# A change to a kernel

A Trainium2 kernel in Tile for eight cores. Each change is traced through the code before it is run; then its result is given, and at the end why.

## The inputs

From the reference program:

~~~python
kernel_name = 'mk_prb_d2_jaxref_r8_631ba5'
~~~

The reference program's inputs, by name, type and shape, before any split over the cores:

~~~text
L0_attn_x: bfloat16 [2, 1024, 128]
L0_attn_Wq: bfloat16 [128, 128]
L0_attn_bq: bfloat16 [128]
L0_attn_Wk: bfloat16 [128, 128]
L0_attn_bk: bfloat16 [128]
L0_attn_Wv: bfloat16 [128, 128]
L0_attn_bv: bfloat16 [128]
L0_attn_Wo: bfloat16 [128, 128]
L0_attn_bo: bfloat16 [128]
L0_ffn_Wr: bfloat16 [8, 128]
L0_ffn_W1: bfloat16 [8, 128, 512]
L0_ffn_b1: bfloat16 [8, 512]
L0_ffn_W2: bfloat16 [8, 512, 128]
L0_ffn_b2: bfloat16 [8, 128]
L1_attn_Wq: bfloat16 [1024, 128]
L1_attn_Wk: bfloat16 [256, 128]
L1_attn_Wv: bfloat16 [256, 128]
L1_attn_Wo: bfloat16 [128, 1024]
L1_ffn_W_in: bfloat16 [2040, 128]
L1_ffn_b_in: bfloat16 [2040]
L1_ffn_W_out: bfloat16 [128, 2040]
~~~

## The kernel

This version passes the check below. Parts that the changes do not touch are left out, as marked.

~~~python
import math
from contextlib import ExitStack
import numpy as np
from concourse import bass, mybir
F32 = mybir.dt.float32
BF = mybir.dt.bfloat16
I16 = mybir.dt.int16
U16 = mybir.dt.uint16
U8 = mybir.dt.uint8
A = mybir.AluOpType
AF = mybir.ActivationFunctionType
AX = mybir.AxisListType
ds = bass.ds
GRP = [list(range(8))]
HS = ("core_b", "hbm")
NCOUNT = 5
LIM0 = 80.0
LIM1 = 100.0
ASET = "natural_log_exp_and_others"
WAVES = [(7, 4), (6, 5), (3, 2), (1, 0)]
ACT_TILES = (2, 2, 4, 4)
POS = {n: n % 4 for n in range(8)}
VC = (0, 8, 16, 24)
ORDER = [
# ... lines 25 to 29 left out
CT = 60.0
BITS = 128.0 / math.log(2.0)
SHIFT = 20.0
# ... lines 33 to 46 left out
def _norm_ppf(p):
    lo, hi = -8.0, 8.0
    for _ in range(80):
        m = 0.5 * (lo + hi)
        if 0.5 * (1.0 + math.erf(m / math.sqrt(2.0))) < p:
            lo = m
        else:
            hi = m
    return 0.5 * (lo + hi)
def _tables():
    S, DH = 1024, 64
# ... lines 58 to 77 left out
def kernel(tc, ins, outs):
    nc = tc.nc
    V, S, G, T, SY = nc.vector, nc.scalar, nc.gpsimd, nc.tensor, nc.sync
# ... lines 81 to 86 left out
    with ExitStack() as st:
        cp = st.enter_context(tc.tile_pool(name="cp", bufs=1))
        ps0 = ExitStack()
        lp = ps0.enter_context(tc.tile_pool(name="lp", bufs=1))
        wk0 = ps0.enter_context(tc.tile_pool(name="wk0", bufs=2))
        ps = ps0.enter_context(tc.tile_pool(name="ps", bufs=1, space=bass.MemoryType.PSUM))
        def big(name="big"):
            return ps.tile([128, 1024], F32, name=name, tag="big", bufs=2)
        def cntp(name="cnt"):
            return ps.tile([128, 512], F32, name=name, tag="cnt", bufs=2)
        def tpp(name="tp"):
            return ps.tile([128, 8, 128], BF, name=name, tag="tp", bufs=1)
        def pvp(name="pv"):
            return ps.tile([128, 512], F32, name=name, tag="pv", bufs=1)
        man = ExitStack()
        after = None
# ... lines 103 to 108 left out
        xb = lp.tile([128, 8, 128], BF, name="xb")
        xo = lp.tile([128, 2, 128], BF, name="xo")
        SY.dma_start(out=xo[:], in_=x[0, ds(jj * 256, 256), :].rearrange("(n p) d -> p n d", p=128))
        SY.dma_start(out=xb[:], in_=x[0].rearrange("(n p) d -> p n d", p=128))
        wr = lp.tile([8, 128], BF, name="wr")
        S.dma_start(out=wr[:], in_=ins["L0_ffn_Wr"][:, :])
        b1 = lp.tile([8, 512], BF, name="b1")
        S.dma_start(out=b1[:], in_=ins["L0_ffn_b1"][:, :])
        wqkv = lp.tile([96, 128], BF, name="wqkv")
        S.dma_start(out=wqkv[0:32], in_=ins["L0_attn_Wq"][:, :])
        S.dma_start(out=wqkv[32:64], in_=ins["L0_attn_Wk"][:, :])
        S.dma_start(out=wqkv[64:96], in_=ins["L0_attn_Wv"][:, :])
        ident = cp.tile([128, 128], BF, name="ident")
        G.dma_start(out=ident[:], in_=id_d[:, :])
        tri = cp.tile([128, 128], BF, name="tri")
        G.dma_start(out=tri[:], in_=tri_d[:, :])
        w1 = lp.tile([128, 8, 512], BF, name="w1")
        w2 = lp.tile([128, 8, 4, 128], BF, name="w2")
        brow = lp.tile([1, 3, 128], BF, name="brow")
        V.memset(brow[:], 0.0)
        b2 = lp.tile([9, 128], BF, name="b2")
        for q4 in range(4):
            eq = slice(2 * q4, 2 * q4 + 2)
            SY.dma_start(out=w1[:, eq], in_=ins["L0_ffn_W1"][eq].rearrange("e d h -> d e h"))
            SY.dma_start(out=w2[:, eq], in_=ins["L0_ffn_W2"][eq].rearrange("e (c p) d -> p e c d", p=128))
# ... lines 134 to 142 left out
        wo0 = lp.tile([128, 128], BF, name="wo0")
        SY.dma_start(out=wo0[:], in_=ins["L0_attn_Wo"][:, :])
        wq1 = lp.tile([128, 2, 128], BF, name="wq1")
        SY.dma_start(out=wq1[:], in_=ins["L1_attn_Wq"][:, :].rearrange("(c p) d -> p c d", p=128))
        wkv1 = lp.tile([128, 128], BF, name="wkv1")
        SY.dma_start(out=wkv1[0:64], in_=ins["L1_attn_Wk"][:, :])
        SY.dma_start(out=wkv1[64:128], in_=ins["L1_attn_Wv"][:, :])
        wo1 = lp.tile([128, 256], BF, name="wo1")
        SY.dma_start(out=wo1[:], in_=ins["L1_attn_Wo"][:, :])
        zt = cp.tile([128, 4, 4, 8], F32, name="zt")
        SY.dma_start(out=zt[:], in_=zt_d[:, :, :, :])
        win = lp.tile([128, 16, 128], BF, name="win")
        SY.dma_start(out=win[:, 0:15, :], in_=ins["L1_ffn_W_in"][0:1920, :].rearrange("(n p) d -> p n d", p=128))
        SY.dma_start(out=win[0:120, 15, :], in_=ins["L1_ffn_W_in"][1920:2040, :])
        wout = cp.tile([128, 2040], BF, name="wout")
        SY.dma_start(out=wout[:], in_=ins["L1_ffn_W_out"][:, :])
        ones = cp.tile([1, 128], BF, name="ones")
        V.memset(ones[:], 1.0)
        ones2 = cp.tile([2, 128], BF, name="ones2")
        V.memset(ones2[:], 1.0)
        onec = cp.tile([128, 1], BF, name="onec")
        V.memset(onec[:], 1.0)
        mhalf = cp.tile([128, 1], F32, name="mhalf")
        V.memset(mhalf[:], -0.5)
        epsb = cp.tile([128, 1], F32, name="epsb")
        V.memset(epsb[:], 1e-5)
        shb = cp.tile([128, 1], F32, name="shb")
        V.memset(shb[:], -SHIFT)
        wpad = lp.tile([128, 2, 128], BF, name="wpad")
        V.memset(wpad[:], 0.0)
        vaug = lp.tile([128, 8, 4, 9], BF, name="vaug")
        V.memset(vaug[:], 1.0)
        cT = lp.tile([9, 256], BF, name="cT")
        V.memset(cT[:], 1.0)
        kTm = lp.tile([128, 4, 1024], BF, name="kTm")
        G.memset(kTm[:], 0.0)
        sel4 = lp.tile([128, 4], BF, name="sel4")
        G.memset(sel4[:], 0.0)
        for h in range(4):
            G.memset(sel4[32 * h : 32 * h + 8, h : h + 1], 1.0)
        sel2 = cp.tile([128, 2], BF, name="sel2")
        G.memset(sel2[:], 0.0)
        G.memset(sel2[0:64, 0:1], 1.0)
        G.memset(sel2[64:128, 1:2], 1.0)
        gm = cp.tile([128, 8, 130], BF, name="gm")
        G.memset(gm[:], 0.0)
        negm = cp.tile([128, 128], BF, name="negm")
        G.tensor_scalar(negm[:], tri[:], -1.0, 3.0e30, A.add, A.mult)
        cs = cp.tile([128, 2, 1024], BF, name="cs")
        G.dma_start(out=cs[:], in_=cs_d[:, :, :])
        def ln_stats(srcs, n, tag):
            mv = cp.tile([128, n, 2], F32, name="mv" + tag)
            for k, s in enumerate(srcs):
                bs = wk0.tile([128, 6], F32, name="bs" + tag, tag="bs", bufs=4)
                V.bn_stats(bs[:], s)
                V.bn_aggr(mv[:, k, :], bs[:])
            rstd = cp.tile([128, n], F32, name="rstd" + tag)
            S.activation(rstd[:], mv[:, :, 1], AF.Ln, bias=epsb[:])
            S.activation(rstd[:], rstd[:], AF.Exp, scale=-0.5)
            return mv, rstd
        def hilo(dst_f, dst_hl, src, mv, rs):
            for k in range(2):
                V.tensor_scalar(dst_f[:, k, :], src[:, k, :], mv[:, k, 0:1], rs[:, k : k + 1], A.subtract, A.mult)
            V.tensor_copy(dst_hl[:, 0], dst_f[:])
            V.tensor_tensor(dst_hl[:, 1], dst_f[:], dst_hl[:, 0], A.subtract)
        def score_scale(qn, kn, base, limit, tpf, cntf, tag):
            mx = cp.tile([128, 2], BF, name="mx" + tag)
            V.tensor_reduce(mx[:, 0:1], qn, AX.X, A.max)
            V.tensor_reduce(mx[:, 1:2], kn, AX.X, A.max)
            tp = tpf()
            T.transpose(tp[0:2, 0, :], mx[:], ident[:])
            m1 = cp.tile([2, 1], F32, name="m1" + tag)
            V.tensor_reduce(m1[:], tp[0:2, 0, :], AX.X, A.max)
            dg = cp.tile([2, 2], BF, name="dg" + tag)
            V.tensor_scalar(dg[:], ident[0:2, 0:2], m1[:], None, A.mult)
            pb = cntf()
            T.matmul(pb[:, 0:2], ones2[:], dg[:], start=True, stop=True)
            pr = cp.tile([128, 2], F32, name="pr" + tag)
            V.tensor_copy(pr[:], pb[:, 0:2])
            pq = cp.tile([128, 1], F32, name="pq" + tag)
            V.tensor_scalar(pq[:], pr[:, 0:1], pr[:, 1:2], 1e-12, A.mult, A.max)
            fl = cp.tile([128, 1], F32, name="fl" + tag)
            V.tensor_scalar(fl[:], pq[:], (limit / base) ** 2, None, A.is_gt)
            sc = cp.tile([128, 1], F32, name="sc" + tag)
            G.tensor_tensor(sc[:], pq[:], mhalf[:], A.pow)
            V.tensor_scalar(sc[:], sc[:], limit, base, A.mult, A.min)
            return sc, fl
        mvo, rso = ln_stats([xo[:, k, :] for k in range(2)], 2, "o")
        xof = lp.tile([128, 2, 128], F32, name="xof")
        xohl = lp.tile([128, 2, 2, 128], BF, name="xohl")
        xoT = lp.tile([128, 2, 256], BF, name="xoT")
        wrT = lp.tile([128, 8], BF, name="wrT")
        comb = lp.tile([128, 2, 8], F32, name="comb")
        combb = lp.tile([128, 2, 8], BF, name="combb")
        b1T = lp.tile([128, 4, 8], F32, name="b1T")
        tp = tpp()
        T.transpose(tp[:, 0, 0:8], wr[:], ident[0:8, 0:8])
        for m in range(4):
# ... lines 241 to 243 left out
        hilo(xof, xohl, xo, mvo, rso)
        tp = tpp()
        for v in range(2):
            for k in range(2):
# ... lines 248 to 253 left out
        m8 = lp.tile([128, 2, 8], F32, name="m8")
        ex = lp.tile([128, 2, 8], F32, name="ex")
        mk = lp.tile([128, 2, 8], F32, name="mk")
        nm = lp.tile([128, 2], F32, name="nm")
        sm = lp.tile([128, 2], F32, name="sm")
        for k in range(2):
            V.max(m8[:, k, :], lg[:, 8 * k : 8 * k + 8])
        V.tensor_scalar(nm[:], m8[:, :, 0], -1.0, None, A.mult)
        for k in range(2):
            S.activation(ex[:, k, :], lg[:, 8 * k : 8 * k + 8], AF.Exp, bias=nm[:, k : k + 1], accum_out=sm[:, k : k + 1])
        V.reciprocal(sm[:], sm[:])
        for k in range(2):
            V.tensor_scalar(mk[:, k, :], lg[:, 8 * k : 8 * k + 8], m8[:, k, 1:2], sm[:, k : k + 1], A.is_ge, A.mult)
        V.tensor_tensor(comb[:], mk[:], ex[:], A.mult)
        V.tensor_copy(combb[:], comb[:])
        tp = tpp()
# ... lines 270 to 273 left out
        mine = lp.tile([128, 256], BF, name="mine")
        mineb = lp.tile([128, 256], BF, name="mineb")
        yacc = lp.tile([128, 2, 128], F32, name="yacc")
        S.preload_act_table(AF.Gelu)
        def expert(e):
            ph = big("hT")
            for m in range(4):
                o = ph[:, 256 * m : 256 * m + 256]
                T.matmul(o, w1[:, e, 128 * m : 128 * m + 128], xoT[:, 0, :], start=True, stop=True)
            hT = wk0.tile([128, 4, 256], BF, name="hT", tag="hT")
            for m in range(4):
                S.activation(hT[:, m, :], ph[:, 256 * m : 256 * m + 256], AF.Gelu, bias=b1T[:, m, e : e + 1])
            return hT
# ... lines 287 to 307 left out
        xn = lp.tile([128, 8, 128], BF, name="xn")
        xnT = lp.tile([128, 1024], BF, name="xnT")
        wvT = lp.tile([128, 32], BF, name="wvT")
        qkT = lp.tile([128, 2, 1024], BF, name="qkT")
        bcol = lp.tile([128, 2], F32, name="bcol")
        bvb = lp.tile([128, 32], F32, name="bvb")
        qsq = lp.tile([128, 2, 1024], BF, name="qsq")
# ... lines 315 to 335 left out
        def prep_b(n, c):
            cl = slice(512 * c, 512 * c + 512)
            pq = pvp("pq")
            T.matmul(pq[:], wpad[:, n, :], xnT[:, cl], start=True, stop=True)
            V.tensor_scalar(qkT[:, n, cl], pq[:], bcol[:, n : n + 1], None, A.add)
            G.tensor_tensor(qsq[:, n, cl], qkT[:, n, cl], qkT[:, n, cl], A.mult)
            if n == 1:
                for h in range(4):
                    hp = slice(32 * h, 32 * h + 8)
                    V.tensor_copy(kTm[hp, h, cl], qkT[hp, 1, cl])
        def prep_c():
            pvv = pvp()
            for k in range(8):
                T.matmul(pvv[:, 32 * k : 32 * k + 32], xnT[:, 128 * k : 128 * k + 128], wvT[:], start=True, stop=True)
            V.tensor_tensor(
                vaug[:, :, :, 0:8],
                pvv[:, 0:256].rearrange("p (n h e) -> p n h e", h=4, e=8),
                bvb[:].rearrange("p (h e) -> p h e", e=8).unsqueeze(1).broadcast_to([128, 8, 4, 8]),
                A.add,
            )
        def prep_d():
            pn = pvp("pn")
            for n in range(2):
                for k in range(8):
                    T.matmul(
                        pn[:, 32 * n + 4 * k : 32 * n + 4 * k + 4], qsq[:, n, 128 * k : 128 * k + 128], sel4[:], start=True, stop=True
                    )
            return score_scale(pn[:, 0:32], pn[:, 32:64], 1.0 / math.sqrt(8.0), LIM0, tpp, pvp, "a")
        wo0T = cp.tile([128, 128], BF, name="wo0T")
        wq1T = cp.tile([128, 256], BF, name="wq1T")
        wq1R = cp.tile([128, 256], BF, name="wq1R")
        wk1T = cp.tile([128, 128], BF, name="wk1T")
        wk1R = cp.tile([128, 128], BF, name="wk1R")
        wv1T = cp.tile([128, 64], BF, name="wv1T")
        wo1T = cp.tile([128, 2, 128], BF, name="wo1T")
# ... lines 371 to 408 left out
        everym = lp.tile([128, 8, 256], BF, name="everym")
# ... lines 410 to 413 left out
        def norm0(h, pv):
            pvr = pv[:, 0:72].rearrange("p (i e) -> p i e", e=9)
            rec = wk0.tile([128, 8, 1], F32, name="rec0", tag="rec0")
            V.reciprocal(rec[:], pvr[:, :, 8:9])
            V.tensor_tensor(
                mineb[:].rearrange("p (i h e) -> p i h e", h=4, e=8)[:, :, h, :],
                pvr[:, :, 0:8],
                rec[:].broadcast_to([128, 8, 8]),
                A.mult,
            )
        def pv0(h, pts):
            pv = pvp()
            for i in range(8):
                for j in range(i + 1):
                    T.matmul(
                        pv[:, 9 * i : 9 * i + 9],
                        pts[j][:, 128 * (i - j) : 128 * (i - j) + 128],
                        vaug[:, j, h, :],
                        start=(j == 0),
                        stop=(j == i),
                    )
            norm0(h, pv)
        winT = cp.tile([128, 16, 128], BF, name="winT")
        woutT = cp.tile([128, 16, 128], BF, name="woutT")
        winTf = winT[:].rearrange("p a b -> p (a b)")
        winLo = cp.tile([128, 2040], BF, name="winLo")
# ... lines 440 to 452 left out
        def prep_wout():
            for c in range(2):
                tp = tpp()
                for k in range(8):
                    n = c * 8 + k
                    w = 120 if n == 15 else 128
                    T.transpose(tp[0:w, k, :], wout[:, 128 * n : 128 * n + w], ident[:])
                if c == 0:
                    V.tensor_copy(woutT[:, 0:8, :], tp[:])
                else:
                    V.tensor_copy(woutT[:, 8:15, :], tp[:, 0:7, :])
                    V.tensor_copy(woutT[0:120, 15, :], tp[0:120, 7, :])
        prev = None
        for h in range(4):
            pts = []
            for j in range(8):
# ... lines 469 to 481 left out
                pt = wk0.tile([128, n], BF, name="pt%d" % j, tag="pt%d" % j)
# ... lines 483 to 491 left out
        f0 = cp.tile([1, 1], mybir.dt.int32, name="f0")
        V.tensor_copy(f0[:], fl0[0:1, :])
        r0 = nc.values_load(f0[0:1, 0:1])
        with tc.If(r0 > 0, preferred_fallthrough_block=False):
            for h in range(4):
                pv = pvp("pvs")
                for i in range(8):
                    N = 128 * (i + 1)
                    sp = big("sS")
                    for c in range(0, N, 512):
                        w = min(512, N - c)
                        last = c + w == N
                        T.matmul(
                            sp[:, c : c + w], qkT[:, 0, 128 * i : 128 * i + 128], kTm[:, h, c : c + w],
                            start=True, stop=not last, skip_group_check=True,
                        )
                        if last:
                            T.matmul(sp[:, N - 128 : N], negm[:], ident[:], start=False, stop=True, skip_group_check=True)
                    nx = wk0.tile([128, 1], F32, name="nx", tag="nx")
                    V.tensor_reduce(nx[:], sp[:, 0:N], AX.X, A.max)
                    V.tensor_scalar(nx[:], nx[:], -1.0 / math.sqrt(8.0), None, A.mult)
                    p = wk0.tile([128, 1024], BF, name="ps0", tag="pt0")
                    S.activation(p[:, 0:N], sp[:, 0:N], AF.Exp, scale=1.0 / math.sqrt(8.0), bias=nx[:])
                    tp = tpp()
                    for j in range(i + 1):
                        T.transpose(tp[:, j, :], p[:, 128 * j : 128 * j + 128], ident[:])
                    pT = wk0.tile([128, 8, 128], BF, name="psT", tag="hT")
                    V.tensor_copy(pT[:, 0 : i + 1, :], tp[:, 0 : i + 1, :])
                    for j in range(i + 1):
                        T.matmul(pv[:, 9 * i : 9 * i + 9], pT[:, j, :], vaug[:, j, h, :], start=(j == 0), stop=(j == i))
                norm0(h, pv)
        every = lp.tile([128, 8, 256], BF, name="every")
# ... lines 524 to 527 left out
        moe4 = lp.tile([128, 4, 2, 128], BF, name="moe4")
        V.tensor_copy(moe4[:].rearrange("p r k d -> p r (k d)"), everym[:, ds(bb * 4, 4), :])
        att4 = lp.tile([128, 8, 4, 32], BF, name="att4")
# ... lines 531 to 534 left out
        attT = lp.tile([128, 8, 128], BF, name="attT")
        tp = tpp()
        for k in range(8):
            T.transpose(tp[:, k, :], att4[:, k].rearrange("p r e -> p (r e)"), ident[:])
# ... lines 539 to 541 left out
        for q in range(2):
            T.matmul(x1p[:, 512 * q : 512 * q + 512], ident[:], xb[:, 4 * q : 4 * q + 4, :], start=True, stop=False, skip_group_check=True)
            T.matmul(
                x1p[:, 512 * q : 512 * q + 512], ident[:], moe4[:, 2 * q : 2 * q + 2], start=False, stop=False, skip_group_check=True
            )
        for k in range(8):
            T.matmul(x1p[:, 128 * k : 128 * k + 128], attT[:, k, :], wo0T[:], start=False, stop=True, skip_group_check=True)
        x1 = x1p[:].rearrange("p (k d) -> p k d", d=128)
        mv1, rs1 = ln_stats([x1[:, k, :] for k in range(8)], 8, "1")
        xn1 = lp.tile([128, 8, 128], BF, name="xn1")
        nb1 = lp.tile([128, 8], F32, name="nb1")
        V.scalar_tensor_tensor(nb1[:], mv1[:, :, 0], -1.0, rs1[:], A.mult, A.mult)
        for k in range(8):
            if k > 3:
                S.activation(xn1[:, k, :], x1[:, k, :], AF.Identity, bias=nb1[:, k : k + 1], scale=rs1[:, k : k + 1])
            else:
                V.tensor_scalar(xn1[:, k, :], x1[:, k, :], mv1[:, k, 0:1], rs1[:, k : k + 1], A.subtract, A.mult)
        x1o = cp.tile([128, 2, 128], F32, name="x1o")
        V.tensor_copy(x1o[:], x1[:, ds(jj * 2, 2), :])
        mvo1 = cp.tile([128, 2, 2], F32, name="mvo1")
        rso1 = cp.tile([128, 2], F32, name="rso1")
        V.tensor_copy(mvo1[:], mv1[:, ds(jj * 2, 2), :])
        V.tensor_copy(rso1[:], rs1[:, ds(jj * 2, 2)])
        xn1T = cp.tile([128, 1024], BF, name="xn1T")
        tp = tpp()
        for k in range(8):
            T.transpose(tp[:, k, :], xn1[:, k, :], ident[:])
        V.tensor_copy(xn1T[:], tp[:].rearrange("p a b -> p (a b)"))
        ps0.close()
        l1 = st.enter_context(tc.tile_pool(name="l1", bufs=1))
        wk = st.enter_context(tc.tile_pool(name="wk", bufs=2))
        ps = st.enter_context(tc.tile_pool(name="ps1", bufs=1, space=bass.MemoryType.PSUM))
        def sps(name="s1"):
            return ps.tile([128, 512], F32, name=name, tag="s1", bufs=2)
        def cntp(name="cnt", par=0):
            return ps.tile([128, 512], F32, name=name, tag="cn%d" % (par % 2), bufs=1)
        def tpp(name="tp"):
            return ps.tile([128, 8, 128], BF, name=name, tag="tp1", bufs=2)
        def pvp(name="pv"):
            return ps.tile([128, 512], F32, name=name, tag="pv1", bufs=2)
        S.preload_act_table(AF.Silu)
        qT = l1.tile([128, 2, 1024], BF, name="qT")
        kT = l1.tile([128, 1024], BF, name="kT")
        xn1o = l1.tile([128, 2, 128], F32, name="xn1o")
        x1hl = l1.tile([128, 2, 2, 128], BF, name="x1hl")
        x1oT = l1.tile([128, 2, 256], BF, name="x1oT")
        acts = [l1.tile([128, 8, 255], BF, name="act%d" % k) for k in range(2)]
        hilo(xn1o, x1hl, x1o, mvo1, rso1)
        tp = tpp()
        for v in range(2):
            for k in range(2):
# ... lines 593 to 595 left out
        def ffn_1(n):
            k, n0 = n // 4, 510 * (n % 4)
            pf = pvp("ff")
            T.matmul(pf[:, 0:510], x1oT[:, 0, 128 * k : 128 * k + 128], winTf[:, n0 : n0 + 510], start=True, stop=False)
            T.matmul(pf[:, 0:510], x1oT[:, 1, 128 * k : 128 * k + 128], winLo[:, n0 : n0 + 510], start=False, stop=True)
            S.activation(acts[k][:].rearrange("p t n -> p (t n)")[:, n0 : n0 + 510], pf[:, 0:510], AF.Silu)
        sq1 = l1.tile([128, 3, 1024], BF, name="sq1")
        ffq = list(range(8))
        for m, (wa, wb, dst) in enumerate((
            (wk1T[:], wk1R[:], kT[:]),
            (wq1T[:, 0:128], wq1R[:, 0:128], qT[:, 0, :]),
            (wq1T[:, 128:256], wq1R[:, 128:256], qT[:, 1, :]),
        )):
            for c in range(2):
                cl = slice(512 * c, 512 * c + 512)
                parts = []
                for n, w in enumerate((wa, wb)):
                    p = sps("proj")
                    T.matmul(p[:], w, xn1T[:, cl], start=True, stop=True)
                    pe = wk.tile([128, 512], BF, name="ropee", tag="ropee", bufs=4)
                    S.copy(pe[:], p[:])
                    if n == 0:
                        G.tensor_tensor(sq1[:, m, cl], pe[:], pe[:], A.mult)
                    r = wk.tile([128, 512], BF, name="ropep", tag="ropep", bufs=4)
                    V.tensor_tensor(r[:], pe[:], cs[:, n, cl], A.mult)
                    parts.append(r)
                V.tensor_tensor(dst[:, cl], parts[0][:], parts[1][:], A.add)
                for _ in range((0, 1, 1, 2, 2, 2)[2 * m + c]):
                    ffn_1(ffq.pop(0))
        v1 = l1.tile([128, 8, 65], BF, name="v1")
        G.memset(v1[:], 1.0)
        pvv = cntp()
        for k in range(8):
            T.matmul(pvv[:, 64 * k : 64 * k + 64], xn1T[:, 128 * k : 128 * k + 128], wv1T[:], start=True, stop=True)
        V.tensor_copy(v1[:, :, 0:64], pvv[:].rearrange("p (n e) -> p n e", e=64))
        TT_ = l1.tile([128, 4, 2, 8], F32, name="TT_")
        TL_ = l1.tile([128, 4, 2, 8], F32, name="TL_")
        TH_ = l1.tile([128, 4, 2, 8], F32, name="TH_")
        def moments():
            ktok = l1.tile([128, 8, 129], BF, name="ktok")
            G.memset(ktok[:, :, 128:129], 8.0)
            tp = tpp()
            for k in range(8):
                T.transpose(tp[:, k, :], kT[:, 128 * k : 128 * k + 128], ident[:])
            V.tensor_copy(ktok[:, :, 0:128], tp[:])
            for i0, i1 in ((4, 8), (0, 4)):
                pg = pvp("pg")
                for i in range(i0, i1):
                    o = pg[:, 65 * (i - i0) : 65 * (i - i0) + 65]
                    for j in range(i + 1):
                        T.matmul(o, ktok[:, j, 0:128], ktok[:, j, 64:129], start=(j == 0), stop=(j == i))
                for t in range(2):
                    hp = slice(64 * t, 64 * t + 64)
                    pgr = pg[hp, 0 : 65 * (i1 - i0)].rearrange("p (i e) -> p i e", e=65)
                    V.tensor_copy(gm[hp, i0:i1, 64 * t : 64 * t + 64], pgr[:, :, 0:64])
                    V.tensor_copy(gm[hp, i0:i1, 128 + t], pgr[:, :, 64])
            m2 = l1.tile([128, 4, 8], F32, name="m2")
            mu = l1.tile([128, 4, 8], F32, name="mu")
            mm = l1.tile([128, 4, 8], F32, name="mm")
            pm = pvp("pm")
            pmu = pm[:, 0:32].rearrange("p (w t) -> p w t", w=4)
            pm2 = pm[:, 32:64].rearrange("p (w t) -> p w t", w=4)
            for w in range(4):
                yt = cntp("yt", w)
                for g, i in enumerate(WAVES[w]):
                    T.matmul(
                        yt[:, 256 * g : 256 * g + 256], gm[:, i, 0:128], qT[:, :, 128 * i : 128 * i + 128], start=True, stop=True
                    )
                zz = wk.tile([128, 2, 2, 128], BF, name="zz", tag="zz")
                for g, i in enumerate(WAVES[w]):
                    V.tensor_tensor(
                        zz[:, g],
                        yt[:, 256 * g : 256 * g + 256].rearrange("p (u q) -> p u q", u=2),
                        qT[:, :, 128 * i : 128 * i + 128],
                        A.mult,
                    )
                for g, i in enumerate(WAVES[w]):
                    for u in range(2):
                        t0 = 4 * g + 2 * u
                        T.matmul(
                            pmu[:, w, t0 : t0 + 2], qT[:, u, 128 * i : 128 * i + 128], gm[:, i, 128:130],
                            start=True, stop=True, skip_group_check=True,
                        )
                        T.matmul(pm2[:, w, t0 : t0 + 2], zz[:, g, u, :], sel2[:], start=True, stop=True, skip_group_check=True)
            V.tensor_tensor(mu[:], pmu, zt[:, :, 2, :], A.mult)
            V.tensor_tensor(m2[:], pm2, zt[:, :, 2, :], A.mult)
            V.tensor_tensor(mm[:], mu[:], mu[:], A.mult)
            V.tensor_tensor(m2[:], m2[:], mm[:], A.subtract)
            V.tensor_scalar(m2[:], m2[:], 1e-12, None, A.max)
            S.activation(m2[:], m2[:], AF.Ln)
            S.activation(m2[:], m2[:], AF.Exp, scale=0.5)
            V.tensor_scalar(mu[:], mu[:], BITS, 16256.0 - 5.5 - SHIFT * BITS, A.mult, A.add)
            V.tensor_tensor(mm[:], m2[:], zt[:, :, 0, :], A.mult)
# ... lines 689 to 694 left out
        def score_range():
            pn = cntp("pn", 1)
            for k in range(8):
                kc = slice(128 * k, 128 * k + 128)
                T.matmul(pn[:, 32 + k : 33 + k], sq1[0:64, 0, kc], sel2[0:64, 0:1], start=True, stop=True)
                for u in range(2):
                    T.matmul(pn[:, 4 * k + 2 * u : 4 * k + 2 * u + 2], sq1[:, 1 + u, kc], sel2[:], start=True, stop=True)
            return score_scale(pn[:, 0:32], pn[:, 32:40], 0.125, LIM1, tpp, pvp, "b")
        mone = l1.tile([128, 8], F32, name="mone")
        G.memset(mone[:], -1.0)
        UE = V
        iot = l1.tile([128, 9], F32, name="iot")
        for r in range(9):
            G.memset(iot[:, r : r + 1], float(r))
        viol = l1.tile([128, 36], F32, name="viol")
        G.memset(viol[:], 0.0)
        sA = l1.tile([128, 6, 128], BF, name="sA")
        sB = l1.tile([128, 4, 128], BF, name="sB")
        W = []
        for w in range(4):
            d = {}
            d["TL"], d["TH"], d["TT"] = TL_[:, w], TH_[:, w], TT_[:, w]
            d["cand"] = l1.tile([128, 8, 9], F32, name="cand%d" % w)
            G.memset(d["cand"][:, :, 0:1], 65536.0)
            d["thr"] = l1.tile([128, 8], F32, name="thr%d" % w)
            d["e"] = [
                l1.tile([128, 4, 128 * (i + 1)], BF, name="e%d" % i)
                for i in WAVES[w]
            ]
            W.append(d)
        def stage_a(w):
            d = W[w]
            for g, i in enumerate(WAVES[w]):
                N = 128 * (i + 1)
                e = d["e"][g]
                for h in range(4):
                    hb = 64 * (h % 2)
                    for c in range(0, N, 512):
                        wd = min(512, N - c)
                        last = c + wd == N
                        sp = sps("s1")
                        T.matmul(
                            sp[:, 0:wd],
                            qT[hb : hb + 64, h // 2, 128 * i : 128 * i + 128],
                            kT[hb : hb + 64, c : c + wd],
                            start=True,
                            stop=not last,
                            skip_group_check=True,
                        )
                        if last:
                            T.matmul(sp[:, wd - 128 : wd], negm[:], ident[:], start=False, stop=True, skip_group_check=True)
                        S.activation(e[:, h, c : c + wd], sp[:, 0:wd], AF.Exp, scale=sc1[:], bias=shb[:])
        def stage_c(w, it):
            d = W[w]
            tl, th, tt = d["TL"], d["TH"], d["TT"]
            na = ACT_TILES[w]
            nd = 8 - na
            i = WAVES[w][1]
            sgn = wk.tile([128, 4], F32, name="sgn", tag="sgn")
            bias = tt[:, 0, nd:8]
            if it == NCOUNT - 1:
                bt = wk.tile([128, 4], F32, name="bt", tag="bt")
                V.tensor_scalar(bt[:, 0:na], tt[:, 0, nd:8], 0.5, None, A.add)
                bias = bt[:, 0:na]
            for n in range(na):
                sg = wk.tile([128, 128 * (i + 1)], BF, name="sg", tag="sg%d" % (w % 2))
                S.activation(
                    sg[:],
                    d["e"][1][:, 4 - na + n, :].bitcast(I16),
                    AF.Sign,
                    bias=bias[:, n : n + 1],
                    scale=-1.0,
                    accum_out=sgn[:, n : n + 1],
                )
            pc = cntp("pc", w)
            for t in range(nd):
                g, h = t // 4, t % 4
                N = 128 * (WAVES[w][g] + 1)
                mk = wk.tile([128, N], BF, name="mk1", tag="mk1%d" % (w % 2), bufs=4)
                V.tensor_scalar(mk[:], d["e"][g][:, h, :].bitcast(I16), tt[:, 0, t : t + 1], None, A.is_gt)
                for c in range(0, N, 64):
                    T.matmul(pc[:, 64 * t : 64 * t + 64], ident[:], mk[:, c : c + 64], start=(c == 0), stop=(c + 64 == N))
            V.tensor_reduce(tt[:, 1, 0:nd], pc[:, 0 : 64 * nd].rearrange("p (h c) -> p h c", c=64), AX.X, A.add)
            V.tensor_scalar(tt[:, 1, nd:8], sgn[:, 0:na], -0.5, 64.0 * (i + 1), A.mult, A.add)
            if it < NCOUNT - 1:
                up = wk.tile([128, 2, 8], U8, name="up", tag="up")
                V.tensor_scalar(up[:], tt[:, 1:2, :].broadcast_to([128, 2, 8]), 64.5, None, A.is_gt)
                dn = wk.tile([128, 2, 8], U8, name="dn", tag="dn")
                V.tensor_scalar(dn[:], tt[:, 1:2, :].broadcast_to([128, 2, 8]), 55.5, None, A.is_lt)
                V.copy_predicated(tl, up[:], tt)
                V.copy_predicated(th, dn[:], tt)
                dd = wk.tile([128, 2, 8], F32, name="dd", tag="dd")
                UE.tensor_tensor(dd[:], tl, th, A.subtract)
                ww = wk.tile([128, 8], F32, name="ww", tag="ww")
                if UE is G:
                    G.tensor_scalar(ww[:], tl[:, 1, :], CT, None, A.subtract)
                    G.tensor_tensor(ww[:], ww[:], dd[:, 0, :], A.mult)
                    G.tensor_tensor(dd[:, 1, :], dd[:, 1, :], mone[:], A.pow)
                    G.tensor_tensor(ww[:], ww[:], dd[:, 1, :], A.mult)
                else:
                    rr = wk.tile([128, 8], F32, name="rr", tag="rr")
                    V.reciprocal(rr[:], dd[:, 1, :])
                    V.tensor_tensor(rr[:], rr[:], dd[:, 0, :], A.mult)
                    V.scalar_tensor_tensor(ww[:], tl[:, 1, :], CT, rr[:], A.subtract, A.mult)
                UE.tensor_tensor(tt[:, 0, :], tl[:, 0, :], ww[:], A.subtract)
                if it == NCOUNT - 2:
                    UE.tensor_scalar(ww[:], tt[:, 0, :], 0.5, 12582912.0, A.subtract, A.add)
                    UE.tensor_scalar(tt[:, 0, :], ww[:], 12582912.0, -10.0, A.subtract, A.max)
        def stage_x(w):
            d = W[w]
            tt, cand = d["TT"], d["cand"]
            v1_, v2_ = (wk.tile([128, 8], F32, name="vi%d" % n, tag="vi%d" % n) for n in range(2))
            G.tensor_scalar(v1_[:], tt[:, 1, :], CT, None, A.subtract)
            G.tensor_tensor(v1_[:], v1_[:], v1_[:], A.mult)
            G.tensor_scalar(v1_[:], v1_[:], 20.25, None, A.is_gt)
            G.tensor_scalar(v2_[:], tt[:, 0, :], 200.0, None, A.is_lt)
            G.tensor_tensor(v1_[:], v1_[:], v2_[:], A.add)
            G.tensor_scalar(v2_[:], zt[:, w, 3, :], -1.0, 1.0, A.mult, A.add)
            G.tensor_tensor(viol[:, VC[w] : VC[w] + 8], v1_[:], v2_[:], A.mult)
            for t in range(8):
                g, h = t // 4, t % 4
                N = 128 * (WAVES[w][g] + 1)
                y = wk.tile([128, N], I16, name="y", tag="y")
                V.tensor_scalar(y[:], d["e"][g][:, h, :].bitcast(I16), tt[:, 0, t : t + 1], 1.0, A.subtract, A.subtract)
                V.max(cand[:, t, 1:9], y[:].bitcast(U16))
            rk = wk.tile([128, 8, 1], F32, name="rk", tag="rk")
            V.tensor_scalar(rk[:, :, 0], tt[:, 1, :], -1.0, 64.0, A.mult, A.add)
            oh = wk.tile([128, 8, 9], F32, name="oh", tag="oh")
            V.tensor_tensor(
                oh[:], iot[:].unsqueeze(1).broadcast_to([128, 8, 9]), rk[:].broadcast_to([128, 8, 9]), A.is_equal
            )
            V.tensor_tensor(oh[:], oh[:], cand[:], A.mult)
            pk = wk.tile([128, 8], F32, name="pk", tag="pk")
            V.tensor_reduce(pk[:], oh[:], AX.X, A.add)
            V.scalar_tensor_tensor(d["thr"][:], pk[:], 65535.0, tt[:, 0, :], A.subtract, A.add)
        def row_block(i, weights, evac):
            po = pvp("po")
            for h in range(4):
                p = weights(h)
                tp = tpp()
                for k in range(i + 1):
                    T.transpose(tp[:, k, :], p[:, 128 * k : 128 * k + 128], ident[:])
                pT = wk.tile([128, 8, 128], BF, name="pT", tag="pT")
                evac(pT[:, 0 : i + 1, :], tp[:, 0 : i + 1, :])
                for k in range(i + 1):
                    T.matmul(po[:, 65 * h : 65 * h + 65], pT[:, k, :], v1[:, k, :], start=(k == 0), stop=(k == i))
            por = po[:, 0:260].rearrange("p (h e) -> p h e", e=65)
            den = wk.tile([128, 4, 1], F32, name="den", tag="den")
            V.tensor_scalar(den[:], por[:, :, 64:65], 1e-30, None, A.max)
            rec = wk.tile([128, 4, 1], F32, name="rec1", tag="rec1")
            V.reciprocal(rec[:], den[:])
            o1 = wk.tile([128, 4, 64], BF, name="o1", tag="o1")
            V.tensor_tensor(o1[:], por[:, :, 0:64], rec[:].broadcast_to([128, 4, 64]), A.mult)
            tp = tpp()
            for c in range(2):
                T.transpose(tp[:, c, :], o1[:, 2 * c : 2 * c + 2, :].rearrange("p h e -> p (h e)"), ident[:])
            oT = wk.tile([128, 2, 128], BF, name="oT", tag="oT")
            evac(oT[:], tp[:, 0:2, :])
            pw = pvp("pw")
            for c in range(2):
                T.matmul(pw[:, 0:128], oT[:, c, :], wo1T[:, c, :], start=(c == 0), stop=(c == 1))
            dst = sA if i in WAVES[0] + WAVES[1] else sB
            evac(dst[:, POS[i], :], pw[:, 0:128])
            return den
        def stage_p(w):
            d = W[w]
            for g, i in enumerate(WAVES[w]):
                N = 128 * (i + 1)
                e = d["e"][g]
                def weights(h):
                    mk = wk.tile([128, N], BF, name="mk2", tag="mk2", bufs=4)
                    V.tensor_scalar(mk[:], e[:, h, :].bitcast(I16), d["thr"][:, 4 * g + h : 4 * g + h + 1], None, A.is_ge)
                    p = wk.tile([128, N], BF, name="p1", tag="p1", bufs=4)
                    (V if w == 3 else G).tensor_tensor(p[:], e[:, h, :], mk[:], A.mult)
                    return p
                den = row_block(i, weights, S.copy)
                if i == 0:
                    G.tensor_scalar(viol[:, 32:36], den[:, :, 0], 1e-28, None, A.is_lt)
        def exact(i):
            N = 128 * (i + 1)
            def weights(h):
                hb = 64 * (h % 2)
                sf = wk.tile([128, N], F32, name="sf", tag="sf", bufs=1)
                sw = wk.tile([128, N], F32, name="sw", tag="sw", bufs=1)
                for c in range(0, N, 512):
                    wd = min(512, N - c)
                    last = c + wd == N
                    sp = sps("sx")
                    T.matmul(
                        sp[:, 0:wd], qT[hb : hb + 64, h // 2, 128 * i : 128 * i + 128], kT[hb : hb + 64, c : c + wd],
                        start=True, stop=not last, skip_group_check=True,
                    )
                    if last:
                        T.matmul(sp[:, wd - 128 : wd], negm[:], ident[:], start=False, stop=True, skip_group_check=True)
                    V.tensor_copy(sf[:, c : c + wd], sp[:, 0:wd])
                nx = wk.tile([128, 1], F32, name="nx1", tag="nx1")
                src = sf
                for r in range(8):
                    m8 = wk.tile([128, 8], F32, name="m8x", tag="m8x")
                    V.max(m8[:], src[:])
                    if r == 0:
                        V.tensor_scalar(nx[:], m8[:, 0:1], -0.125, None, A.mult)
                    if r < 7:
                        V.match_replace(sw[:], m8[:], src[:], -3.3e38)
                        src = sw
                p = wk.tile([128, N], BF, name="px", tag="p1", bufs=4)
                S.activation(p[:], sf[:], AF.Exp, scale=0.125, bias=nx[:])
                mk = wk.tile([128, N], BF, name="mkx", tag="mk2", bufs=4)
                V.tensor_scalar(mk[:], sf[:], m8[:, 7:8], None, A.is_ge)
                V.tensor_tensor(p[:], p[:], mk[:], A.mult)
                return p
            row_block(i, weights, V.tensor_copy)
        def guard(w0, cols):
            pf = pvp("pf")
            vb = wk.tile([128, 36], BF, name="vb", tag="vb")
            V.tensor_copy(vb[:, 0 : len(cols)], viol[:, cols[0] : cols[-1] + 1])
            T.matmul(pf[0:1, 0 : len(cols)], onec[:], vb[:, 0 : len(cols)], start=True, stop=True)
            fs = wk.tile([1, 1], F32, name="fs", tag="fs")
            V.tensor_reduce(fs[:], pf[0:1, 0 : len(cols)], AX.X, A.add)
            fi = wk.tile([1, 1], mybir.dt.int32, name="fi", tag="fi")
            V.tensor_tensor(fi[:], fs[:], fl1[0:1, :], A.add)
            rf = nc.values_load(fi[0:1, 0:1])
            with tc.If(rf > 0, preferred_fallthrough_block=False):
                for w in (w0, w0 + 1):
                    for i in WAVES[w]:
                        exact(i)
        def ffn_2(k):
            act = acts[k]
            dec = wk.tile([128, 8, 255], BF, name="dec", tag="dec", bufs=1)
            V.tensor_scalar(dec[:], act[:], 0.0, None, A.is_gt)
            mt = wk.tile([128, 8, 255], BF, name="mt", tag="mt", bufs=1)
            G.memset(mt[:, :, 0:1], 1.0)
            for d in range(7):
                p0, p1 = 2**d - 1, 2 ** (d + 1) - 1
                w = 2**d
                nxt = mt[:, :, p1 : p1 + 2 * w].rearrange("p t (n c) -> p t n c", c=2)
                G.tensor_tensor(nxt[:, :, :, 1], mt[:, :, p0 : p0 + w], dec[:, :, p0 : p0 + w], A.mult)
                G.tensor_tensor(nxt[:, :, :, 0], mt[:, :, p0 : p0 + w], nxt[:, :, :, 1], A.subtract)
            G.tensor_tensor(act[:], act[:], mt[:], A.mult)
        def ffn_3(k):
            actf = acts[k][:].rearrange("p t n -> p (t n)")
            aT = wk.tile([128, 16, 128], BF, name="aT", tag="aT", bufs=1)
            for c in range(2):
                tp = tpp()
                for u in range(8):
                    n = c * 8 + u
                    w = 120 if n == 15 else 128
                    T.transpose(tp[0:w, u, :], actf[:, 128 * n : 128 * n + w], ident[:])
                if c == 0:
                    S.copy(aT[:, 0:8, :], tp[:])
                else:
                    S.copy(aT[:, 8:15, :], tp[:, 0:7, :])
                    S.copy(aT[0:120, 15, :], tp[0:120, 7, :])
            pw = pvp("pw2")
            for n in range(16):
                w = 120 if n == 15 else 128
                T.matmul(pw[:, 0:128], aT[0:w, n, :], woutT[0:w, n, :], start=(n == 0), stop=(n == 15))
            V.tensor_tensor(sA[:, 4 + k, :], pw[:, 0:128], x1o[:, k, :], A.add)
        gA = l1.tile([128, 8, 768], BF, name="gA")
        gB = l1.tile([128, 8, 512], BF, name="gB")
        def exch(dst, src):
            with tc.collective(replica_groups=GRP, shared_outs=[dst[:]], sems=1) as cc:
                (recv,) = cc.sems
                inc = cc.remote_dma_broadcast_einops(
                    dst[:], src[:].rearrange("p k d -> p (k d)"), remote_sem=recv, repeat="R p f -> S p R f"
                )
                cc.wait_inc(recv, inc, acquire=[dst[:]])
        out = outs[0]
        def finish(src, blocks):
            for b in range(2):
                pr = cntp("pr", b)
                for r in range(4):
                    T.matmul(pr[:], ident[:], src[:, 4 * b + r, 0:512], start=(r == 0), stop=False, skip_group_check=True)
                for n, i in enumerate(blocks):
                    T.matmul(
                        pr[:, 128 * n : 128 * n + 128],
                        ident[:],
                        gA[:, 4 * b + i // 2, 512 + 128 * (i % 2) : 640 + 128 * (i % 2)],
                        start=False,
                        stop=True,
                        skip_group_check=True,
                    )
                fin = wk.tile([128, 4, 128], BF, name="fin", tag="fin", bufs=4)
                V.tensor_copy(fin[:].rearrange("p k d -> p (k d)"), pr[:])
                n = 0
                while n < 4:
                    m = n + 1
                    while m < 4 and blocks[m] == blocks[m - 1] + 1:
                        m += 1
                    i0 = blocks[n]
# ... lines 985 to 990 left out
        sc1 = fl1 = None
# ... lines 992 to 1021 left out
~~~

## The check

Each version is built for the chip and then run in the instruction-level simulator with its race detector on. The run must end, and the outputs must be finite and agree with the reference within bounds. A version can fail by a data race, a semaphore race, a deadlock, NaN or inf, wrong values, a read of memory that it has not written, or a refusal by the build. The simulator fills memory that was never written with NaN and refuses most reads of bytes that still belong to an earlier tile. Tile gives a tile its slot at its first write; tiles of one tag take their slots in the order in which the code first writes them, while other ready work may be reordered; a deadlock over slots is found when the kernel is built.

## Change 1, to the kernel above

~~~diff
--- before.py
+++ after.py
@@ -188,6 +188,8 @@
         G.memset(gm[:], 0.0)
         negm = cp.tile([128, 128], BF, name="negm")
         G.tensor_scalar(negm[:], tri[:], -1.0, 3.0e30, A.add, A.mult)
+        nbig = cp.tile([128, 128], BF, name="nbig")
+        G.tensor_scalar(nbig[:], ident[:], -30720.0, None, A.mult)
         cs = cp.tile([128, 2, 1024], BF, name="cs")
         G.dma_start(out=cs[:], in_=cs_d[:, :, :])
         def ln_stats(srcs, n, tag):
@@ -572,11 +574,11 @@
         wk = st.enter_context(tc.tile_pool(name="wk", bufs=2))
         ps = st.enter_context(tc.tile_pool(name="ps1", bufs=1, space=bass.MemoryType.PSUM))
         def sps(name="s1"):
-            return ps.tile([128, 512], F32, name=name, tag="s1", bufs=2)
+            return ps.tile([128, 512], F32, name=name, tag="s1", bufs=3)
         def cntp(name="cnt", par=0):
             return ps.tile([128, 512], F32, name=name, tag="cn%d" % (par % 2), bufs=1)
         def tpp(name="tp"):
-            return ps.tile([128, 8, 128], BF, name=name, tag="tp1", bufs=2)
+            return ps.tile([128, 8, 128], BF, name=name, tag="tp1", bufs=1)
         def pvp(name="pv"):
             return ps.tile([128, 512], F32, name=name, tag="pv1", bufs=2)
         S.preload_act_table(AF.Silu)
@@ -743,7 +745,7 @@
                         )
                         if last:
                             T.matmul(sp[:, wd - 128 : wd], negm[:], ident[:], start=False, stop=True, skip_group_check=True)
-                        S.activation(e[:, h, c : c + wd], sp[:, 0:wd], AF.Exp, scale=sc1[:], bias=shb[:])
+                        S.activation(e[:, h, c : c + wd], sp[:, 0:wd], AF.Exp, scale=0.125, bias=shb[:])
         def stage_c(w, it):
             d = W[w]
             tl, th, tt = d["TL"], d["TH"], d["TT"]
@@ -827,17 +829,8 @@
             pk = wk.tile([128, 8], F32, name="pk", tag="pk")
             V.tensor_reduce(pk[:], oh[:], AX.X, A.add)
             V.scalar_tensor_tensor(d["thr"][:], pk[:], 65535.0, tt[:, 0, :], A.subtract, A.add)
-        def row_block(i, weights, evac):
-            po = pvp("po")
-            for h in range(4):
-                p = weights(h)
-                tp = tpp()
-                for k in range(i + 1):
-                    T.transpose(tp[:, k, :], p[:, 128 * k : 128 * k + 128], ident[:])
-                pT = wk.tile([128, 8, 128], BF, name="pT", tag="pT")
-                evac(pT[:, 0 : i + 1, :], tp[:, 0 : i + 1, :])
-                for k in range(i + 1):
-                    T.matmul(po[:, 65 * h : 65 * h + 65], pT[:, k, :], v1[:, k, :], start=(k == 0), stop=(k == i))
+            V.tensor_scalar(d["thr"][:], d["thr"][:], 1.0, None, A.max)
+        def row_out(i, po, copy):
             por = po[:, 0:260].rearrange("p (h e) -> p h e", e=65)
             den = wk.tile([128, 4, 1], F32, name="den", tag="den")
             V.tensor_scalar(den[:], por[:, :, 64:65], 1e-30, None, A.max)
@@ -849,25 +842,45 @@
             for c in range(2):
                 T.transpose(tp[:, c, :], o1[:, 2 * c : 2 * c + 2, :].rearrange("p h e -> p (h e)"), ident[:])
             oT = wk.tile([128, 2, 128], BF, name="oT", tag="oT")
-            evac(oT[:], tp[:, 0:2, :])
+            copy(oT[:], tp[:, 0:2, :])
             pw = pvp("pw")
             for c in range(2):
                 T.matmul(pw[:, 0:128], oT[:, c, :], wo1T[:, c, :], start=(c == 0), stop=(c == 1))
             dst = sA if i in WAVES[0] + WAVES[1] else sB
-            evac(dst[:, POS[i], :], pw[:, 0:128])
+            copy(dst[:, POS[i], :], pw[:, 0:128])
             return den
         def stage_p(w):
             d = W[w]
             for g, i in enumerate(WAVES[w]):
                 N = 128 * (i + 1)
                 e = d["e"][g]
-                def weights(h):
-                    mk = wk.tile([128, N], BF, name="mk2", tag="mk2", bufs=4)
-                    V.tensor_scalar(mk[:], e[:, h, :].bitcast(I16), d["thr"][:, 4 * g + h : 4 * g + h + 1], None, A.is_ge)
-                    p = wk.tile([128, N], BF, name="p1", tag="p1", bufs=4)
-                    (V if w == 3 else G).tensor_tensor(p[:], e[:, h, :], mk[:], A.mult)
-                    return p
-                den = row_block(i, weights, S.copy)
+                drop = []
+                for h in range(4):
+                    mk = wk.tile([128, N], BF, name="mk2", tag="mk2", bufs=6)
+                    V.tensor_scalar(mk[:], e[:, h, :].bitcast(I16), d["thr"][:, 4 * g + h : 4 * g + h + 1], None, A.is_lt)
+                    drop.append(mk)
+                po = pvp("po")
+                for k in range(i + 1):
+                    kc = slice(128 * k, 128 * k + 128)
+                    sp = sps("sT")
+                    for t in range(2):
+                        hp = slice(64 * t, 64 * t + 64)
+                        T.matmul(
+                            sp[:, 256 * t : 256 * t + 256], kT[hp, kc], qT[hp, :, 128 * i : 128 * i + 128],
+                            start=True, stop=False, skip_group_check=True,
+                        )
+                    for h in range(4):
+                        c = 256 * (h % 2) + 128 * (h // 2)
+                        T.matmul(sp[:, c : c + 128], drop[h][:, kc], nbig[:], start=False, stop=True, skip_group_check=True)
+                    pT = wk.tile([128, 512], BF, name="pT", tag="pT", bufs=3)
+                    S.activation(pT[:], sp[:], AF.Exp, scale=sc1[:], bias=shb[:])
+                    for h in range(4):
+                        c = 256 * (h % 2) + 128 * (h // 2)
+                        T.matmul(
+                            po[:, 65 * h : 65 * h + 65], pT[:, c : c + 128], v1[:, k, :],
+                            start=(k == 0 and h == 0), stop=(k == i), skip_group_check=True,
+                        )
+                den = row_out(i, po, S.copy)
                 if i == 0:
                     G.tensor_scalar(viol[:, 32:36], den[:, :, 0], 1e-28, None, A.is_lt)
         def exact(i):
@@ -897,13 +910,23 @@
                     if r < 7:
                         V.match_replace(sw[:], m8[:], src[:], -3.3e38)
                         src = sw
-                p = wk.tile([128, N], BF, name="px", tag="p1", bufs=4)
+                p = wk.tile([128, N], BF, name="px", tag="p1", bufs=1)
                 S.activation(p[:], sf[:], AF.Exp, scale=0.125, bias=nx[:])
-                mk = wk.tile([128, N], BF, name="mkx", tag="mk2", bufs=4)
+                mk = wk.tile([128, N], BF, name="mkx", tag="mk2", bufs=6)
                 V.tensor_scalar(mk[:], sf[:], m8[:, 7:8], None, A.is_ge)
                 V.tensor_tensor(p[:], p[:], mk[:], A.mult)
                 return p
-            row_block(i, weights, V.tensor_copy)
+            po = pvp("po")
+            for h in range(4):
+                p = weights(h)
+                tp = tpp()
+                for k in range(i + 1):
+                    T.transpose(tp[:, k, :], p[:, 128 * k : 128 * k + 128], ident[:])
+                pT = wk.tile([128, 8, 128], BF, name="pTx", tag="pTx", bufs=1)
+                V.tensor_copy(pT[:, 0 : i + 1, :], tp[:, 0 : i + 1, :])
+                for k in range(i + 1):
+                    T.matmul(po[:, 65 * h : 65 * h + 65], pT[:, k, :], v1[:, k, :], start=(k == 0), stop=(k == i))
+            row_out(i, po, V.tensor_copy)
         def guard(w0, cols):
             pf = pvp("pf")
             vb = wk.tile([128, 36], BF, name="vb", tag="vb")
~~~

### Trace

1. The hunks, in order.
 - `nbig`: new [128,128] BF tile in `cp`, written by `G.tensor_scalar` from `ident`.
 - PSUM tags: `s1` goes from 2 to 3 buffers, `tp1` from 2 to 1.
 - `stage_a`: the Exp scale changes from `sc1[:]` to 0.125.
 - `stage_x`: `d["thr"]` is clamped to at least 1.0.
 - `row_block` is removed; its tail becomes `row_out(i, po, copy)`.
 - `stage_p`: drop masks in `mk2` (6 buffers), transposed scores `sT` in tag `s1`, `pT` as [128,512] with 3 buffers, one `po` filled k-outer and h-inner.
 - `exact`: `p1` has 1 buffer, `mk2` 6, new tag `pTx` 1; the old head loop is inlined.

2. `nbig`. GpSimd reads `ident` (SBUF, loaded by its own DMA queue) and writes SBUF, so no PSUM operand arises. -30720 is -15 * 2048, exact in BF. The whole tile is written before any `stage_p`, and Tile supplies the wait. It lives in `cp`, so closing `ps0` does not free it.

3. PSUM banks. `s1` 3, `cn0` 1, `cn1` 1, `tp1` 1 (8*128*2 = 2048 bytes), `pv1` 2: eight banks, exactly the eight that exist.

4. Does one `tp1` slot lock up? In `ffn_3` c=0 transposes eight blocks and `S.copy(aT[:, 0:8, :], tp[:])` reads them before c=1 writes. In `moments` the copy to `ktok` frees it. In `exact`, each head's `tp` is read by `V.tensor_copy(pT[:, 0 : i + 1, :], ...)` before the next head, and `row_out`'s tile follows. Every printed holder is read out before the next first write, and no printed holder needs a second one. The readers in `score_scale` are printed: `V.tensor_reduce(m1[:], tp[0:2, 0, :], ...)`. Closed for the printed users.

5. Work slots. `stage_p` holds four `drop` tiles over the k loop, six slots; `pT` is consumed within its k trip. `po` takes one `pv1` slot, and `o1` reads it before `pw` needs to exist; two slots serve. In `exact` one `px` is live per head and the transposes finish with it before the next. Space: `mk2` +4 KiB, `p1` -6 KiB, `pT` 4 to 3 KiB, `pTx` +2 KiB, `nbig` +256 bytes; the `wk` side shrinks. The early phase grows by 256 bytes only, a small growth.

6. Is the scale split between 0.125 and `sc1` harmful? `score_scale` ends `V.tensor_scalar(sc[:], sc[:], limit, base, A.mult, A.min)` with base 0.125, so `sc1` differs only where the product exceeds (100/0.125)^2, which is the condition that raises `fl`, which `guard` adds before its If. On unflagged inputs both equal 0.125. `pr` is broadcast through `ones2`, so `sc1` has the same value on every partition and survives the transposed layout.

7. The masks. Causally masked entries of `e` are exp of about -3.75e29, bits 0. With `thr` at least 1, `is_lt` gives 1 for them, so the missing `negm` in `sT` is covered. Short rows with negative `thr` keep all positive entries. `T.matmul(..., drop[h][:, kc], nbig[:])` yields out[key, query] = -30720 * drop[query, key], the orientation of `sT`. Times 0.125 it is -3840, whose exp is 0. The intent holds provided the product is added to the score.

8. Column mapping. t=0 uses partitions 0:64, which are heads 0 and 2 (u = 0, 1), at columns 0..127 and 128..255; t=1 gives heads 1 and 3 at 256..383 and 384..511. c for h = 0, 1, 2, 3 is 0, 256, 128, 384. It matches the `qT[hb : hb + 64, h // 2, ...]` of `stage_a`. The `kT` operand is likewise split, 64 rows for each t.

9. Is the mask really added? Run one trip, say i=7, k=0, with one 2 KiB bank for `sp`.
 - t=0: `start=True` on columns 0..255. Bits of the bank cleared, scores written, bits 0..255 set.
 - t=1: `start=True` on columns 256..511 of the same bank and the same 128 partitions. In the Trainium skill's PSUM page the first matmul's flag clears bits over the whole 2 KiB bank on the quadrants written, whichever bytes it writes. Bits 0..255 become clear, their data staying; bits 256..511 are set.
 - h=0: `start=False` at columns 0..127. The bits are clear, so the product overwrites: the score of head 0 is replaced by 0 or -30720.
 - h=1: columns 256..383, bits set, added properly.
 - h=2: columns 128..255, bits clear, overwritten.
 - h=3: columns 384..511, added.
 The middle trips and the last (k=i) repeat this on a fresh `sp`; i=0 does it as well. `skip_group_check=True` only silences the check.

10. What does that give? `S.activation(pT[:], sp[:], AF.Exp, scale=sc1[:], bias=shb[:])` then yields exp(-20) for every kept key of heads 0 and 2 and 0 for the dropped ones. The division by `den` turns this into a flat mean over the selected 64 keys. All finite, `den` about 64*exp(-20) = 1.3e-7, far above 1e-28, so `viol` does not fire and `exact` does not repair it. Heads 1 and 3 are right.

11. Does `po` suffer similarly? Its only `start` is at `k == 0 and h == 0`. That clears the bank, h=1..3 at k=0 find clear bits and overwrite columns 65..259, and later k add. Correct under the same rule. Under a narrower rule that clears only the written columns, `po` would instead add onto stale bits, so the two spots cannot both come out right unless stale bits happen to be clear.

12. Another matter in `sT`: the t=0 and t=1 matmuls use row tiles 0 and 64 and write one bank. The Trainium skill's tiling passage leaves ordering across row tiles of a shared bank to software, and reports a collision error for such writes from one tiling mode. Tile gives two TensorE instructions only queue order. Whether the detector reports this here is not settled by the code; it is a possible data race, met at the same matmuls.

13. `exact` and `row_out`. In `exact`, h groups in `po` run one after another, each finished before the next start; the finished data is not cleared. `row_out` receives `po` and writes `sA` or `sB` as before.

14. Weighing. The second `start=True` in `sp` destroys the accumulation of heads 0 and 2 in every block on any schedule, and it stays finite. The shared bank between row tiles is a possible earlier report, less certain. Flat weights in half the heads should exceed the bounds, unless scores are nearly equal. The forecast is wrong values.

Verdict before the run: it gives wrong values (chance of passing: 6 in 100).

### Result

The version failed with a data race.

~~~text
concourse.bass_interp.WorkerRaceCondition: Worker process crashed during simulation: 1 (exit code 1), 2 (exit code 1), 3 (exit code 1), 4 (exit code 1), 5 (exit code 1), 6 (exit code 1), 7 (exit code 1), 8 (exit code 1)
Worker 1 raised bass_rust.PsumBankConflict: PSUM bank conflict (core 0): PE WRITE(sT_3551) and the earlier PE WRITE(sT_3551) both use PSUM bank 1, partitions 0-31, and nothing orders them: the earlier instruction is PE instruction #2672 and engine PE is only synchronized with PE instructions through #2662. PSUM collision: two Tensor Engine matmuls from different row tiles (stationary operands at SBUF partitions 0 and 64, tiling mode 64x128) write the same PSUM bank quadrant (partitions 0-127 and 0-127) without ordering. The PE array runs different row tiles of one tiling mode concurrently; on  [cut]
Prior Instruction I-3552 :  PE Matmult wait:S[Activation_88]>=198 out=[dt.float32@sT_3551_set:[[512, 128], [1, 256]]] in=[dt.bfloat16@qT_1774_set+896:[[2048, 64], [1024, 2], [1, 128]], dt.bfloat16@kT_1775_set:[[1024, 64], [1, 128]]] start_tensor_calc=True stop_tensor_calc=False tile_size=(64, 128) tile_position=(0, 0) ldweights=False  layer=timed_kernel
Current Instruction I-3553 :  PE Matmult out=[dt.float32@sT_3551_set+256:[[512, 128], [1, 256]]] in=[dt.bfloat16@qT_1774_set+131968:[[2048, 64], [1024, 2], [1, 128]], dt.bfloat16@kT_1775_set+65536:[[1024, 64], [1, 128]]] start_tensor_calc=True stop_tensor_calc=False tile_size=(64, 128) tile_position=(64, 0) ldweights=False  layer=timed_kernel
Prior Instruction Traceback:
File "kernel.py", line 1024, in kernel
stage_p(*args)
File "kernel.py", line 868, in stage_p
T.matmul(
~~~

## Trying a fix

Step 12 found it: I-3552 and I-3553 are the t=0 and t=1 matmuls of `sT_3551`, row tiles 0 and 64, mode 64x128, both in bank 1. The message is cut after "on". Each t needs its own `sps` tile, which also removes step 9's second clearing.

~~~diff
--- before.py
+++ after.py
@@ -863,16 +863,18 @@
                 for k in range(i + 1):
                     kc = slice(128 * k, 128 * k + 128)
-                    sp = sps("sT")
+                    pT = wk.tile([128, 512], BF, name="pT", tag="pT", bufs=3)
                     for t in range(2):
                         hp = slice(64 * t, 64 * t + 64)
+                        sp = sps("sT")
                         T.matmul(
-                            sp[:, 256 * t : 256 * t + 256], kT[hp, kc], qT[hp, :, 128 * i : 128 * i + 128],
+                            sp[:, 0:256], kT[hp, kc], qT[hp, :, 128 * i : 128 * i + 128],
                             start=True, stop=False, skip_group_check=True,
                         )
-                    for h in range(4):
-                        c = 256 * (h % 2) + 128 * (h // 2)
-                        T.matmul(sp[:, c : c + 128], drop[h][:, kc], nbig[:], start=False, stop=True, skip_group_check=True)
-                    pT = wk.tile([128, 512], BF, name="pT", tag="pT", bufs=3)
-                    S.activation(pT[:], sp[:], AF.Exp, scale=sc1[:], bias=shb[:])
+                        for u in range(2):
+                            T.matmul(
+                                sp[:, 128 * u : 128 * u + 128], drop[2 * u + t][:, kc], nbig[:],
+                                start=False, stop=True, skip_group_check=True,
+                            )
+                        S.activation(pT[:, 256 * t : 256 * t + 256], sp[:, 0:256], AF.Exp, scale=sc1[:], bias=shb[:])
                     for h in range(4):
                         c = 256 * (h % 2) + 128 * (h // 2)
~~~

Each `sT` tile is now written by one 64-row tile and by full-height masks, the pairing `stage_a` already uses. Its single start covers columns 0 to 255, so all four masks add. Columns in `pT` stay as `po` reads them. Two tiles per trip fit the three `s1` slots, each freed by its Exp; no tile size changes. The remaining risk is a hidden fault in the k-outer `po` accumulation or the new mask's values, which seems small. Chance of passing: 86 in 100.

The patched version passed the check.

The pass confirms that separate `sT` tiles remove the row-tile conflict, and the patch cures it; it was not run on a chip. No run tested the single start per bank alone. The patch keeps the whole change but gives up one 512-column Exp per trip for two of 256, and takes two `s1` slots per trip instead of one. The printed code shows no other place to mend.

## Why change 1 failed

The rule is in the message and in the Trainium skill's PSUM page: two row tiles of one tiling mode must not write one bank and quadrant without ordering. Queue order does not supply it. Before the change, `stage_a` gave each head's 64-row scores their own `sps("s1")` tile. A run on the chip would go wrong too: the page records a collision error for such writes of four or more columns.

The trace in hindsight. Step 14 chose wrongly. Step 12 had found the pair and the rule, then closed with "Whether the detector reports this here is not settled by the code", and step 14 called it "less certain". The check as stated has a race detector, the two matmuls are adjacent with no wait in between, and a race is reported at the instruction, before any output is compared. That placed it ahead of wrong values.

Step 9's bit arithmetic agrees with the rule that it cites. It is a real second fault, but the failing run stopped before any output could show it. The patched version does not have it, since each `sT` bank gets a single `start=True`, ahead of its masks.

Step 10's 1.3e-7 holds for 64 kept keys (64 * 2.06e-9); rows with fewer keys give less, down to about 2e-9, still above 1e-28. Step 11's last sentence is only a hypothetical: on trn2 the whole-bank rule holds.

To carry over. When a change runs matmuls from two partition halves and sends both products to one PSUM bank, compare the stationary operands' start partitions: different row tiles of one tiling mode can collide in a shared bank and quadrant unless something beyond queue order orders them. Rank such a race before wrong values.
